# A change to a kernel

A Trainium2 kernel in raw Bass. Each change is traced through the code before it is run; then its result is given, and at the end why.

## The inputs

From the reference program:

~~~python
kernel_name = 'mk_decoder_preln_d1_seqx_r4_75b89a'
~~~

The reference program's inputs, by name, type and shape:

~~~text
x: float32 [4, 512, 512]
ctx_1024: float32 [4, 512, 256]
L0_attn_Wq: float32 [512, 2048]
L0_attn_Wk: float32 [512, 128]
L0_attn_Wv: float32 [512, 128]
L0_attn_Wo: float32 [2048, 512]
L0_xattn_in_proj_w: float32 [512, 256]
L0_xattn_conv_w: float32 [512, 1, 4]
L0_xattn_conv_b: float32 [512]
L0_xattn_x_proj_w: float32 [48, 512]
L0_xattn_dt_proj_w: float32 [512, 16]
L0_xattn_dt_proj_b: float32 [512]
L0_xattn_A_log: float32 [512, 16]
L0_xattn_D: float32 [512]
L0_ffn_gate_w: float32 [32, 512]
L0_ffn_gate_bias: float32 [32]
L0_ffn_fc1_w: float32 [256, 512]
L0_ffn_fc2_w: float32 [512, 256]
L0_ffn_w1: float32 [32, 256, 256]
L0_ffn_w2: float32 [32, 256, 256]
L0_ffn_shared_up_w: float32 [1024, 512]
L0_ffn_shared_down_w: float32 [512, 1024]
~~~

## The kernel

This version passes the check below. Parts that the changes do not touch are left out, as marked.

~~~python
from contextlib import ExitStack
import concourse.bass as bass
from concourse import mybir
F32 = mybir.dt.float32
F32R = mybir.dt.float32r
ACT = mybir.ActivationFunctionType
ALU = mybir.AluOpType
AX_X = mybir.AxisListType.X
P = 128
T = 512
HI, LO = 0, 1
XK_KHI, XK_KLO, XK_ROWS = 8, 9, 10
DT, DTU, Y0 = 0, 1, 2
EPS = 1e-5
class Dims:
    def __init__(self, x, ctx_in, wq, wk, in_proj, xproj, dtproj, a_log, w1):
        self.B, _, self.D = x.shape
        self.C = ctx_in.shape[2]
        self.HD = wk.shape[1]
        self.H = wq.shape[1] // self.HD
        self.KT = self.D // P
        self.CT = self.C // P
        self.ST = T // P
        self.R = dtproj.shape[1]
        self.N = a_log.shape[1]
        self.E, self.I, self.L = w1.shape
def split_matmul(pe, out, lhs_hi, lhs_lo, rhs_hi, rhs_lo, start, stop):
    pe.matmul(out, lhs_hi, rhs_hi, start=start, stop=False)
    pe.matmul(out, lhs_hi, rhs_lo, start=False, stop=False)
    return pe.matmul(out, lhs_lo, rhs_hi, start=False, stop=stop)
def split_matmuls(pe, out, lhs, rhs):
    n = len(lhs)
    for k in range(n):
        last = split_matmul(pe, out, *lhs[k], *rhs[k], k == 0, k == n - 1)
    return last
def layer_norm(dve, chain, n0, src, dst, stats, mv, sc, var_ok, std_ok, std_count, done):
    tiles = src.shape[1]
    for s in range(tiles):
        dve.bn_stats(stats[:, s], src[:, s]).then_inc(chain, 1)
    for s in range(tiles):
        dve.wait_ge(chain, n0 + s + 1)
        dve.bn_aggr(mv[:, s], stats[:, s]).then_inc(chain, 1)
    n = n0 + 2 * tiles
    dve.wait_ge(chain, n)
    dve.tensor_scalar(sc[:, 0], mv[:, :, 1], EPS, None, ALU.add).then_inc(var_ok, 1)
    dve.wait_ge(std_ok, std_count)
    dve.reciprocal(sc[:, 2], sc[:, 1]).then_inc(chain, 1)
    dve.wait_ge(chain, n + 1)
    dve.tensor_tensor(sc[:, 3], sc[:, 0], sc[:, 2], ALU.mult).then_inc(chain, 1)
    dve.wait_ge(chain, n + 2)
    dve.tensor_tensor(sc[:, 4], sc[:, 1], sc[:, 3], ALU.add).then_inc(chain, 1)
    dve.wait_ge(chain, n + 3)
    dve.tensor_scalar(sc[:, 3], sc[:, 4], 0.5, None, ALU.mult).then_inc(chain, 1)
    dve.wait_ge(chain, n + 4)
    dve.reciprocal(sc[:, 5], sc[:, 3]).then_inc(chain, 1)
    dve.wait_ge(chain, n + 5)
# ... lines 57 to 63 stand in the diff
        ps = lambda n: ctx.enter_context(nc.psum_tensor(n, [P, T], F32))
        ident = g.ident
        wraw = sb("wraw", [P, KT, HD * 2])
        wk_sp = sb("wk_sp", [P, 2, KT, HD], F32R)
        wv_sp = sb("wv_sp", [P, 2, KT, HD], F32R)
        wi_nat = sb("wi_nat", [P, KT, dm.C])
        wi_t = sb("wi_t", [P, CT, dm.D])
        xp_nat = sb("xp_nat", [R + 2 * N, dm.D])
        xp_t = sb("xp_t", [P, KT, R + 2 * N])
        dp_nat = sb("dp_nat", [P, KT, R])
        dp_t = sb("dp_t", [R, dm.D])
        cw = sb("cw", [P, KT, 4])
        cb = sb("cb", [P, KT])
        db = sb("db", [P, KT])
        dsk = sb("dsk", [P, KT])
        alog = sb("alog", [P, KT, N])
# ... lines 80 to 85 stand in the diff
        mv = sb("mv", [P, ST, 2])
        sc = sb("sc", [P, 6, ST])
        xk = sb("xk", [P, XK_ROWS, T], F32R)
# ... lines 89 to 93 left out
        acc = sb("acc", [P, KT, T])
# ... lines 95 to 100 left out
        mam = sb("mam", [P, 3, KT, T])
        tpx = [ps("tpx0"), ps("tpx1")]
        cps, kps, vps, mps = ps("cps"), ps("kps"), ps("vps"), ps("mps")
# ... lines 104 to 116 stand in the diff
            sp.sem_inc(xk_st, 16)
            sp.sem_inc(v_st, 16)
            sp.sem_inc(mam_st, 16)
            sp.sem_inc(bc_st, 32)
            sp.sem_inc(wq_st, 32)
            sp.dma_start(x_nat[:], x[0].rearrange("(s p) f -> p s f", p=P)).then_inc(x_in, 16)
            sp.dma_start(c_nat[:], ctx_in[0].rearrange("(s p) f -> p s f", p=P)).then_inc(c_in, 16)
            for dst, src in ((wi_nat[:], in_proj.rearrange("(k p) c -> p k c", p=P)), (xp_nat[:], xproj),
                             (dp_nat[:], dtproj.rearrange("(k p) r -> p k r", p=P)),
                             (wraw[:, :, 0:HD], Wk.rearrange("(k p) d -> p k d", p=P)),
                             (wraw[:, :, HD:2 * HD], Wv.rearrange("(k p) d -> p k d", p=P)),
                             (cw[:], conv_w.rearrange("(k p) o j -> p k (o j)", p=P)),
                             (cb[:], conv_b.rearrange("(k p) -> p k", p=P)),
                             (db[:], dt_b.rearrange("(k p) -> p k", p=P)),
# ... lines 131 to 137 stand in the diff
                sp.wait_ge(wq_h, b + 1)
# ... lines 139 to 144 stand in the diff
                sp.wait_ge(k_lo, b + 2)
                sp.dma_start(scr.xk[b], xk[:].bitcast(F32)).then_inc(xk_st, 16)
                sp.wait_ge(xd_ok, b + 1)
                for two in range(2):
                    sp.dma_start(bc_v[b, two], xdbl[R + two * N:R + (two + 1) * N, :]).then_inc(bc_st, 16)
                sp.wait_ge(dtu_ok, b + 2)
                sp.wait_ge(y0_ok, b * 4 + 4)
                sp.dma_start(scr.mam[b], mam[:]).then_inc(mam_st, 16)
            for b in range(B - 1):
                weights(b)
                sp.wait_ge(xn_ok, b * 4 + 4)
                sp.dma_start(x_nat[:], x[b + 1].rearrange("(s p) f -> p s f", p=P)).then_inc(x_in, 16)
                sp.wait_ge(c_ps, b * 2 + 2)
                sp.dma_start(c_nat[:], ctx_in[b + 1].rearrange("(s p) f -> p s f", p=P)).then_inc(c_in, 16)
                stores(b)
# ... lines 160 to 165 stand in the diff
            sp.wait_ge(bc_st, 32 * B + 32)
        @block.gpsimd
        def _(pool):
            pool.sem_inc(cor_ok, 1)
            pool.sem_inc(dt_ok, 1)
            pool.sem_inc(dtu_ok, 1)
            pool.memset(ident[:], 0.0).then_inc(ident0, 1)
            pool.memset(x_pad[:, :, 0:3], 0.0).then_inc(zpad, 1)
            pool.wait_ge(ident0, 1)
            pool.affine_select(out=ident[:], in_=ident[:], compare_op=ALU.not_equal, fill=1.0, base=0,
                               pattern=[[-1, P]], channel_multiplier=1).then_inc(ident1, 1)
# ... lines 177 to 182 stand in the diff
                pool.wait_ge(cor_ok, b + 2)
                pool.wait_ge(mam_st, b * 16 + 16)
                pool.tensor_tensor(mam[:, DT], vraw[:], ew[:], ALU.add).then_inc(dt_ok, 1)
                pool.wait_ge(dt_ok, b + 2)
                pool.wait_ge(u_ok, b * 4 + 4 + 4)
                pool.tensor_tensor(mam[:, DTU], mam[:, DT], u[:], ALU.mult).then_inc(dtu_ok, 1)
        @block.scalar
        def _(act):
# ... lines 191 to 195 left out
            act.copy(wi_t[:, 0], tpx[0][:]).then_inc(w_sb, 1)
            act.wait_ge(w_tp, 2)
            act.copy(wi_t[:, 1], tpx[1][:]).then_inc(w_sb, 1)
            act.wait_ge(w_tp, 3)
            act.copy(xp_t[:], cps[:, 0:KT * (R + 2 * N)]).then_inc(w_sb, 1)
            act.wait_ge(w_tp, 4)
            act.copy(dp_t[:], kps[0:R, :]).then_inc(w_sb, 1)
# ... lines 203 to 208 stand in the diff
                    if k == 0:
                        act.wait_ge(xk_st, b * 16 + 16)
                    act.wait_ge(tpx_ps, b * 4 + k + 1 + 4)
                    act.copy(xk[:, k], tpx[k % 2][:]).then_inc(xk_hi, 1)
                for k in range(CT):
                    act.wait_ge(c_ps, b * 2 + k + 1)
                    act.copy(c_t[:, k], cps[:]).then_inc(ct_ok, 1)
                for e in range(KT):
                    act.wait_ge(x_ps, b * 4 + e + 1)
                    act.wait_ge(conv, b * 16 + 13 + e)
                    act.copy(x_pad[:, e, 3:3 + T], xps[e % 2][:]).then_inc(xpad_ok, 1)
                act.wait_ge(k_ps, b + 1)
                act.copy(xk[:, XK_KHI], kps[:]).then_inc(k_hi, 1)
                act.wait_ge(v_ps, b * 2 + 1)
                act.copy(v_t[:], vps[:]).then_inc(v_sb, 1)
                act.wait_ge(v_ps, b * 2 + 2)
                act.wait_ge(v_st, b * 16 + 16)
                act.copy(v_nat[:], vps[:]).then_inc(v_sb, 1)
                for e in range(KT):
                    if e == 0:
                        act.wait_ge(m_ps, b * 5 + 1)
                        act.wait_ge(dtu_ok, b + 1)
                    act.wait_ge(conv, b * 16 + 12 + e + 1 + 16)
                    act.activation(u[:, e], acc[:, e], ACT.Silu).then_inc(u_ok, 1)
                act.wait_ge(m_ps, b * 5 + 1 + 5)
                act.wait_ge(bc_st, b * 32 + 32)
                act.copy(xdbl[:], mps[0:R + 2 * N, :]).then_inc(xd_ok, 1)
                act.wait_ge(av, b + 1)
                act.activation(ea[:], ea[:], ACT.Exp).then_inc(e_ok, 1)
                act.wait_ge(e_ok, b + 1)
                act.wait_ge(r_ok, b + 1)
                act.activation(el[:], ea[:], ACT.Ln, bias=1.0).then_inc(l_ok, 1)
                act.wait_ge(mam_st, b * 16 + 16)
# ... lines 242 to 304 left out
        def _(pe):
# ... lines 306 to 322 left out
            with pe.Fori(0, B) as b:
# ... lines 324 to 346 left out
                split_matmuls(pe, kps[:], [(wk_sp[:, HI, k], wk_sp[:, LO, k]) for k in range(KT)], rhs).then_inc(k_ps, 1)
                pe.wait_ge(v_sb, b * 2 + 1)
                split_matmuls(pe, vps[:], [(wv_sp[:, HI, k], wv_sp[:, LO, k]) for k in range(KT)], rhs).then_inc(v_ps, 1)
# ... lines 350 to 354 left out
                pe.wait_ge(dv, b * 4 + 1)
# ... lines 356 to 358 left out
                pe.wait_ge(xd_ok, b + 1)
                for e in range(KT):
# ... lines 361 to 728 stand in the diff
    with ExitStack() as ctx:
        sb = lambda n, s, d=F32: ctx.enter_context(nc.sbuf_tensor(n, s, d))
        ident = g.ident
        up_n = sb("up_n", [P, SJ, dm.D])
        dn_n = sb("dn_n", [P, KT, S])
        f1_n = sb("f1_n", [P, LT, dm.D])
        f2_n = sb("f2_n", [P, KT, L])
        gt_n = sb("gt_n", [E, dm.D])
        wps = [ctx.enter_context(nc.psum_tensor(f"wps{i}", [P, T], F32)) for i in range(4)]
        gt_in, f1_in, f2_in, up_in, dn_in, w_ps, w_hi, w_lo = [
            ctx.enter_context(nc.semaphore("w_" + n)) for n in "gt_in f1_in f2_in up_in dn_in w_ps w_hi w_lo".split()]
# ... lines 740 to 781 left out
def gate_route_shared(nc, dm, g, gate_bias, scr):
    B, KT, ST, E, L, S = dm.B, dm.KT, dm.ST, dm.E, dm.L, dm.S
    LT, SJ = L // P, S // P
    G, TOPG, TOPK, ROUTED = 4, 2, 8, 2.5
# ... lines 786 to 788 left out
        sb = lambda n, s, d=F32: ctx.enter_context(nc.sbuf_tensor(n, s, d))
# ... lines 790 to 1030 left out
def routed_experts(nc, dm, g, w1, w2, scr):
    E, I, L, B = dm.E, dm.I, dm.L, dm.B
# ... lines 1033 to 1037 left out
    with ExitStack() as ctx:
        sb = lambda n, s, d=F32: ctx.enter_context(nc.sbuf_tensor(n, s, d))
# ... lines 1040 to 1045 left out
        rc = sb("rc", [P, 2, T])
# ... lines 1047 to 1052 left out
        (wt_ps, w_hi, w_lo, z_ps, r_ok, c_ok, h_ok, hh_ok, hl_ok, y_ps, ye_hi, ye_lo) = [
            ctx.enter_context(nc.semaphore("e_" + n)) for n in names]
# ... lines 1055 to 1183 left out
def routed_output(nc, dm, g, scr, out):
    B, ST, LT = dm.B, dm.ST, dm.L // P
    with ExitStack() as ctx:
        part = ctx.enter_context(nc.sbuf_tensor("part", [P, B, ST, T], F32))
        ops = [ctx.enter_context(nc.psum_tensor(f"o{i}", [P, T], F32)) for i in range(4)]
        o_ps, o_ok, o_st = [ctx.enter_context(nc.semaphore("o_" + n)) for n in "ps ok st".split()]
        p_in = [ctx.enter_context(nc.semaphore(f"o_in{b}")) for b in range(B)]
        block = ctx.enter_context(nc.Block())
        @block.sync
        def _(sp):
            for b in range(B):
                sp.dma_start(part[:, b], scr.part[b]).then_inc(p_in[b], 16)
            for b in range(B):
                sp.wait_ge(o_ok, (b + 1) * ST)
                sp.dma_start(out[b].rearrange("(s p) f -> p s f", p=P), part[:, b]).then_inc(o_st, 16)
            sp.wait_ge(o_st, 16 * B)
        @block.tensor
        def _(pe):
            for n in range(B * ST):
# ... lines 1203 to 1205 left out
                split_matmuls(pe, ops[n % 4][:], [(g.yl[:, HI, l, c], g.yl[:, LO, l, c]) for l in range(LT)],
                              [(g.fc2_t[:, HI, l], g.fc2_t[:, LO, l]) for l in range(LT)]).then_inc(o_ps, 1)
        @block.vector
        def _(dve):
            for n in range(B * ST):
# ... lines 1211 to 1214 left out
                dve.tensor_tensor(part[:, b, s], part[:, b, s], ops[n % 4][:], ALU.add).then_inc(o_ok, 1)
class Held:
    pass
class Scratch:
    pass
def program(nc, a, out):
    dm = Dims(a["x"], a["ctx_1024"], a["L0_attn_Wq"], a["L0_attn_Wk"], a["L0_xattn_in_proj_w"], a["L0_xattn_x_proj_w"],
              a["L0_xattn_dt_proj_w"], a["L0_xattn_A_log"], a["L0_ffn_w1"])
    dm.S = a["L0_ffn_shared_up_w"].shape[0]
# ... lines 1224 to 1229 stand in the diff
    scr.bc = dram("bc", [dm.B, dm.N, 2, T])
    scr.x1 = dram("x1", [dm.B, P, dm.ST, dm.D])
    scr.part = dram("part", [dm.B, P, dm.ST, dm.D])
    scr.cw = dram("cw", [dm.E, dm.B * T])
    scr.y = dram("y", [dm.B, P, dm.KT, T])
    with ExitStack() as ctx:
        g = Held()
# ... lines 1237 to 1245 stand in the diff
        with ExitStack() as shared:
            held = lambda n, s: shared.enter_context(nc.sbuf_tensor(n, s, F32R))
# ... lines 1248 to 1250 left out
            g.dn_t = held("dn_t", [P, 2, dm.S // P, dm.D])
# ... lines 1252 to 1254 left out
        g.yl = ctx.enter_context(nc.sbuf_tensor("yl", [P, 2, dm.L // P, dm.B * T], F32R))
# ... lines 1256 to 1274 left out
~~~

## The check

Each version is built for the chip and then run in the instruction-level simulator with its race detector on. The run must end, and the outputs must be finite and agree with the reference within bounds. A version can fail by a data race, a semaphore race, a deadlock, NaN or inf, wrong values, a read of memory that it has not written, or a refusal by the build. The simulator fills memory that was never written with NaN and refuses most reads of bytes that still belong to an earlier tile.

## Change 1, to the kernel above

~~~diff
--- before.py
+++ after.py
@@ -57,7 +57,7 @@
     for s in range(tiles):
         done(dve.tensor_scalar(dst[:, s], src[:, s], mv[:, s, 0:1], sc[:, 5, s:s + 1], ALU.subtract, ALU.mult))
     return n + 5
-def prepare(nc, dm, g, x, ctx_in, Wq, Wk, Wv, in_proj, conv_w, conv_b, xproj, dtproj, dt_b, a_log, d_skip, scr):
+def prepare(nc, dm, g, x, ctx_in, Wq, Wk, Wv, Wo, in_proj, conv_w, conv_b, xproj, dtproj, dt_b, a_log, d_skip, scr):
     B, KT, ST, CT, N, R, H, HD = dm.B, dm.KT, dm.ST, dm.CT, dm.N, dm.R, dm.H, dm.HD
     with ExitStack() as ctx:
         sb = lambda n, s, d=F32: ctx.enter_context(nc.sbuf_tensor(n, s, d))
@@ -80,6 +80,8 @@
         wq_in = sb("wq_in", [P, H * HD])
         wq_hi = sb("wq_hi", [P, H * HD], F32R)
         wq_lo = sb("wq_lo", [P, H * HD], F32R)
+        wo_in = sb("wo_in", [P, H // B, dm.D])
+        wo_sp = sb("wo_sp", [P, H // B, 2, dm.D], F32R)
         x_nat = sb("x_nat", [P, ST, T])
         xn = sb("xn", [P, ST, T])
         stats = sb("stats", [P, ST, 6])
@@ -104,13 +106,15 @@
         xps = [ps("xps0"), ps("xps1")]
         names = ("w_in wq_ld wq_h wq_l wq_st ident0 ident1 w_tp w_sb w_spl zpad a_ok x_in c_in xn_ok var_ok "
                  "std_ok tpx_ps xk_hi xk_lo k_ps k_hi k_lo v_ps v_sb c_ps ct_ok x_ps xpad_ok conv u_ok m_ps "
-                 "xd_ok dv av e_ok l_ok w_ok r_ok cor_ok dt_ok dtu_ok y0_ok chain xk_st v_st mam_st bc_st lmin").split()
+                 "xd_ok dv av e_ok l_ok w_ok r_ok cor_ok dt_ok dtu_ok y0_ok chain xk_st v_st mam_st bc_st lmin wo_ld wo_h wo_l wo_st").split()
         (w_in, wq_ld, wq_h, wq_l, wq_st, ident0, ident1, w_tp, w_sb, w_spl, zpad, a_ok, x_in, c_in, xn_ok, var_ok,
          std_ok, tpx_ps, xk_hi, xk_lo, k_ps, k_hi, k_lo, v_ps, v_sb, c_ps, ct_ok, x_ps, xpad_ok, conv, u_ok, m_ps,
          xd_ok, dv, av, e_ok, l_ok, w_ok, r_ok, cor_ok, dt_ok, dtu_ok, y0_ok, chain, xk_st, v_st, mam_st,
-         bc_st, lmin) = [ctx.enter_context(nc.semaphore("p_" + n)) for n in names]
+         bc_st, lmin, wo_ld, wo_h, wo_l, wo_st) = sems = [nc.alloc_semaphore("p_" + n) for n in names]
+        ctx.callback(nc.clear_and_free_semaphores, sems)
         block = ctx.enter_context(nc.Block())
         bc_v = scr.bc.rearrange("b n two t -> b two n t")
+        wo_v = scr.wo.rearrange("(b h) p two f -> b p h two f", b=B)
         wq_v = scr.wq.rearrange("h p two k c -> k two p h c")
         @block.sync
         def _(sp):
@@ -131,7 +135,10 @@
                              (dsk[:], d_skip.rearrange("(k p) -> p k", p=P)),
                              (alog[:], a_log.rearrange("(k p) n -> p k n", p=P))):
                 sp.dma_start(dst, src, allow_slow_non_contiguous=True).then_inc(w_in, 16)
+            sp.sem_inc(wo_st, 16)
             def weights(b):
+                sp.wait_ge(wo_st, b * 16 + 16)
+                sp.dma_start(wo_in[:], Wo.rearrange("(b h p) f -> b p h f", p=P, b=B)[b]).then_inc(wo_ld, 16)
                 sp.wait_ge(wq_st, b * 32 + 32)
                 sp.dma_start(wq_in[:], Wq.rearrange("(k p) n -> k p n", p=P)[b]).then_inc(wq_ld, 16)
             def stores(b):
@@ -139,6 +146,8 @@
                 sp.dma_start(wq_v[b, HI], wq_hi[:].bitcast(F32).rearrange("p (h c) -> p h c", c=HD)).then_inc(wq_st, 16)
                 sp.wait_ge(wq_l, b + 1)
                 sp.dma_start(wq_v[b, LO], wq_lo[:].bitcast(F32).rearrange("p (h c) -> p h c", c=HD)).then_inc(wq_st, 16)
+                sp.wait_ge(wo_l, b + 1)
+                sp.dma_start(wo_v[b], wo_sp[:].bitcast(F32)).then_inc(wo_st, 16)
                 sp.wait_ge(v_sb, b * 2 + 3)
                 sp.dma_start(scr.v[b], v_nat[:]).then_inc(v_st, 16)
                 sp.wait_ge(xk_lo, b * 4 + 4 + 2)
@@ -160,6 +169,7 @@
             weights(B - 1)
             stores(B - 1)
             sp.wait_ge(wq_st, 32 * B + 32)
+            sp.wait_ge(wo_st, 16 * B + 16)
             sp.wait_ge(mam_st, 16 * B + 16)
             sp.wait_ge(xk_st, 16 * B + 16)
             sp.wait_ge(v_st, 16 * B + 16)
@@ -177,6 +187,8 @@
             with pool.Fori(0, B) as b:
                 pool.wait_ge(wq_h, b + 1)
                 pool.tensor_tensor(wq_lo[:], wq_in[:], wq_hi[:].bitcast(F32), ALU.subtract).then_inc(wq_l, 1)
+                pool.wait_ge(wo_h, b + 1)
+                pool.tensor_tensor(wo_sp[:, :, LO], wo_in[:], wo_sp[:, :, HI].bitcast(F32), ALU.subtract).then_inc(wo_l, 1)
                 pool.wait_ge(lmin, b + 1)
                 pool.tensor_tensor(ew[:], ea[:], ew[:], ALU.subtract).then_inc(cor_ok, 1)
                 pool.wait_ge(r_ok, b + 2)
@@ -203,6 +215,9 @@
             act.wait_ge(w_in, 160)
             act.activation(alog[:], alog[:], ACT.Exp).then_inc(a_ok, 1)
             with act.Fori(0, B) as b:
+                act.wait_ge(wo_ld, b * 16 + 16)
+                act.wait_ge(wo_st, b * 16 + 16)
+                act.copy(wo_sp[:, :, HI], wo_in[:]).then_inc(wo_h, 1)
                 act.wait_ge(var_ok, b + 1)
                 act.activation(sc[:, 1], sc[:, 0], ACT.Sqrt).then_inc(std_ok, 1)
                 for k in range(KT):
@@ -361,368 +376,355 @@
                     if e:
                         pe.wait_ge(dv, b * 4 + e + 1)
                     pe.matmul(mps[:], dp_t[:, e * P:e * P + P], xdbl[0:R, :], start=True, stop=True).then_inc(m_ps, 1)
-def attention_and_scan(nc, dm, g, x, Wo, scr):
+def attention_and_scan(nc, dm, g, x, scr):
     B, KT, ST, N, H, HD = dm.B, dm.KT, dm.ST, dm.N, dm.H, dm.HD
     GH = 4
+    STEPS = GH * ST
     TPB = H // GH
     TURNS = B * TPB
     NG = N // TPB
     PIECES = NG * KT
     SCALE = float(HD) ** -0.5
-    RING = 4
+    DA, HB, ADD_LAG = 4, 8, 4
+    T_LAG, V_LAG = 5, 6
+    OUT0 = V_LAG
+    PROJECT = {0: [(1, 0)], 1: [(1, 1)], 2: [(1, 2), (1, 3)], 5: [(2, 0), (2, 1)], 6: [(2, 2), (2, 3)],
+               10: [(3, k) for k in range(KT)], 12: [(4, 0)], 13: [(4, 1)], 14: [(4, 2), (4, 3)]}
+    Q_OUT = {3: 1, 7: 2, 11: 3, 15: 4}
+    SCANS = [1, 1, 1, 0, 0, 1, 2, 2, 2, 2, 1, 0, 1, 1, 1, 0]
+    FIRST_SCAN = [sum(SCANS[:i]) for i in range(STEPS + 1)]
     with ExitStack() as ctx:
         sb = lambda n, s, d=F32: ctx.enter_context(nc.sbuf_tensor(n, s, d))
         ps = lambda n: ctx.enter_context(nc.psum_tensor(n, [P, T], F32))
         ident = g.ident
         xk_s = sb("xk_s", [P, 2, XK_ROWS, T], F32R)
         wq_s = sb("wq_s", [P, GH, 2, KT, HD], F32R)
-        wo_s = sb("wo_s", [P, 2, GH, dm.D])
+        wo_s = sb("wo_s", [P, GH, 2, dm.D], F32R)
         v_s = sb("v_s", [P, T])
         q_s = sb("q_s", [P, 2, 2, T], F32R)
         p_s = sb("p_s", [P, 2, ST, T])
         pt_s = sb("pt_s", [P, 2, T])
-        o_s = sb("o_s", [P, GH, T])
-        xa = sb("xa", [P, 2, ST, T])
-        mam_s = sb("mam_s", [P, 2, 3, KT, T])
-        d_a = sb("d_a", [P, RING, T])
-        hb = sb("hb", [P, RING, T])
+        o_s = sb("o_s", [P, GH, 2, T], F32R)
+        xa = sb("xa", [P, ST, T])
+        mam_s = sb("mam_s", [P, 3, KT, T])
+        d_a = sb("d_a", [P, DA, T])
+        hb = sb("hb", [P, HB, T])
         bcs = sb("bcs", [P, 2, 2, T])
-        nmax = sb("nmax", [P, GH * ST])
-        rsum = sb("rsum", [P, GH * ST])
-        rinv = sb("rinv", [P, GH * ST])
+        nmax = sb("nmax", [P, STEPS])
+        rsum = sb("rsum", [P, STEPS])
+        rinv = sb("rinv", [P, STEPS])
         qps, ops = ps("qps"), ps("ops")
         sps = [ps("sps0"), ps("sps1")]
         tps = [ps("tps0"), ps("tps1")]
         ups = [ps("ups0"), ps("ups1")]
-        names = ("xk_in v_in wo_in x_in mam_in q_ps q_hi q_lo s_ps smax p_exp rc p_nrm t_ps pt_sb pv o_sb out_ps acc "
-                 "m_da m_dbu m_scan m_prod m_add x1_st y_st").split()
-        (xk_in, v_in, wo_in, x_in, mam_in, q_ps, q_hi, q_lo, s_ps, smax, p_exp, rc, p_nrm, t_ps, pt_sb, pv, o_sb,
-         out_ps, acc, m_da, m_dbu, m_scan, m_prod, m_add, x1_st, y_st) = [
+        names = ("xk_in wo_in x_in q_ps q_hi q_lo s_ps smax p_exp rc p_nrm t_ps pt_sb pv o_hi o_lo out_ps acc "
+                 "m_da m_dbu m_scan m_prod m_add x1_st").split()
+        (xk_in, wo_in, x_in, q_ps, q_hi, q_lo, s_ps, smax, p_exp, rc, p_nrm, t_ps, pt_sb, pv, o_hi, o_lo,
+         out_ps, acc, m_da, m_dbu, m_scan, m_prod, m_add, x1_st) = [
             ctx.enter_context(nc.semaphore("a_" + n)) for n in names]
-        wq_in = [ctx.enter_context(nc.semaphore(f"a_wq_in{j}")) for j in range(GH)]
-        bc_in = [ctx.enter_context(nc.semaphore(f"a_bc_in{j}")) for j in range(2)]
+        several = lambda n, m: [ctx.enter_context(nc.semaphore(f"a_{n}{j}")) for j in range(m)]
+        wq_in, bc_in, v_in = several("wq_in", GH), several("bc_in", 2), several("v_in", ST)
+        dt_in, y_in, y_st = several("dt_in", KT), several("y_in", KT), several("y_st", KT)
         block = ctx.enter_context(nc.Block())
-        PLAN = [2, 5, 3, 3, 3]
-        FIRST = [sum(PLAN[:i]) for i in range(5)]
-        def part(i):
-            return range(FIRST[i], FIRST[i] + PLAN[i])
         @block.sync
         def _(sp):
             def load_xk(b):
                 sp.dma_start(xk_s[:, b % 2].bitcast(F32), scr.xk[b]).then_inc(xk_in, 16)
             def load_wq(G):
                 sp.dma_start(wq_s[:, G % GH].bitcast(F32), scr.wq[G % H]).then_inc(wq_in[G % GH], 16)
+            def load_wo(it):
+                h0 = it % TPB * GH
+                sp.dma_start(wo_s[:].bitcast(F32), scr.wo[h0:h0 + GH].rearrange("h p two f -> p h two f"))\
+                    .then_inc(wo_in, 16)
             def load_bc(n):
                 sp.dma_start(bcs[:, n % 2], scr.bc[n // N, n % N].rearrange("(o t) c -> o t c", o=1)
                              .to_broadcast([P, 2, T])).then_inc(bc_in[n % 2], 16)
-            def load_mam(b):
-                sp.dma_start(mam_s[:, b % 2], scr.mam[b]).then_inc(mam_in, 16)
-            def load_x(b):
-                sp.dma_start(xa[:, b % 2], x[b].rearrange("(s p) f -> p s f", p=P)).then_inc(x_in, 16)
-            def load_wo(it):
-                h0 = it % TPB * GH
-                sp.dma_start(wo_s[:, it % 2], Wo[h0 * HD:(h0 + GH) * HD, :].rearrange("(h p) f -> p h f", p=P))\
-                    .then_inc(wo_in, 16)
+            def load_dt(b, k):
+                sp.dma_start(mam_s[:, DT:DTU + 1, k], scr.mam[b, :, DT:DTU + 1, k]).then_inc(dt_in[k], 16)
+            def load_y(b, k):
+                sp.dma_start(mam_s[:, Y0, k], scr.mam[b, :, Y0, k]).then_inc(y_in[k], 16)
+            def store_y(b, k):
+                sp.dma_start(scr.y[b, :, k], mam_s[:, Y0, k]).then_inc(y_st[k], 16)
+            def load_v(b, t):
+                sp.dma_start(v_s[:, t * P:t * P + P], scr.v[b, :, t * P:t * P + P]).then_inc(v_in[t], 16)
             load_wq(0)
             load_xk(0)
             load_bc(0)
-            load_mam(0)
-            for G in range(1, GH):
+            for k in range(KT):
+                load_dt(0, k)
+            load_wq(1)
+            load_bc(1)
+            for k in range(KT):
+                load_y(0, k)
+            for G in range(2, GH):
                 load_wq(G)
-            load_bc(1)
-            sp.dma_start(v_s[:], scr.v[0]).then_inc(v_in, 16)
-            load_x(0)
+            for t in range(ST):
+                load_v(0, t)
+            sp.wait_ge(q_ps, 1)
+            load_wq(GH)
+            load_wo(0)
+            sp.dma_start(xa[:], x[0].rearrange("(s p) f -> p s f", p=P)).then_inc(x_in, 16)
             for it in range(TURNS):
+                b = it // TPB
+                new = it % TPB == 0
                 for j in range(GH):
                     G = it * GH + j
+                    if new and j == 0 and b:
+                        for k in range(KT):
+                            sp.wait_ge(m_scan, it * PIECES - KT + k + 1 + DA)
+                            load_dt(b, k)
+                        for k in range(KT):
+                            sp.wait_ge(m_add, it * PIECES - KT + k + 1 + HB)
+                            store_y(b - 1, k)
+                        for k in range(KT):
+                            sp.wait_ge(y_st[k], 16 * b)
+                            load_y(b, k)
                     if 2 <= G + 1 < TURNS * NG:
                         sp.wait_ge(m_prod, G * KT)
                         load_bc(G + 1)
-                    if G + GH < B * H:
-                        sp.wait_ge(q_ps, G + 1)
-                        load_wq(G + GH)
-                    if j == 0 and it:
-                        sp.wait_ge(pv, G * ST + 2)
-                        sp.dma_start(v_s[:], scr.v[it // TPB]).then_inc(v_in, 16)
-                    b = it // TPB
-                    if j == 1:
-                        if it >= 2:
-                            sp.wait_ge(out_ps, (it - 1) * ST + 4)
-                            sp.wait_ge(wo_in, it * 16)
+                    if G + 1 + GH < B * H:
+                        sp.wait_ge(q_ps, G + 2)
+                        load_wq(G + 1 + GH)
+                    if new and j == 1:
+                        if b:
+                            for t in range(ST):
+                                sp.wait_ge(pv, it * STEPS - ST + t + 1 + 2)
+                                load_v(b, t)
+                        if b + 1 < B:
+                            if b:
+                                sp.wait_ge(s_ps, it * STEPS + 8)
+                                sp.wait_ge(xk_in, 16 * (b + 1))
+                            load_xk(b + 1)
+                    if j == 2 and it:
+                        sp.wait_ge(out_ps, it * ST + 4)
                         load_wo(it)
-                    if it % TPB == 0 and j == 1 and b + 1 < B:
-                        if b:
-                            sp.wait_ge(s_ps, it * GH * ST + 8)
-                            sp.wait_ge(xk_in, 16 * (b + 1))
-                        load_xk(b + 1)
-                    if it % TPB == 0 and j == 2 and b:
+                    if j == 3 and new and b:
                         sp.wait_ge(acc, it * ST + 2)
-                        sp.dma_start(scr.x1[b - 1], xa[:, (b - 1) % 2]).then_inc(x1_st, 16)
-                        sp.wait_ge(m_add, it * PIECES + 4)
-                        sp.dma_start(scr.y[b - 1], mam_s[:, (b - 1) % 2, Y0]).then_inc(y_st, 16)
-                    if it % TPB == 0 and j == 3 and b + 1 < B:
-                        if b:
-                            sp.wait_ge(x1_st, 16 * b)
-                            sp.wait_ge(x_in, 16 * (b + 1))
-                        load_x(b + 1)
-                        if b:
-                            sp.wait_ge(y_st, 16 * b)
-                            sp.wait_ge(mam_in, 16 * (b + 1))
-                        load_mam(b + 1)
-            sp.wait_ge(m_add, TURNS * PIECES + 4)
-            sp.dma_start(scr.y[B - 1], mam_s[:, (B - 1) % 2, Y0]).then_inc(y_st, 16)
+                        sp.dma_start(scr.x1[b - 1], xa[:]).then_inc(x1_st, 16)
+                        sp.wait_ge(x1_st, 16 * b)
+                        sp.dma_start(xa[:], x[b].rearrange("(s p) f -> p s f", p=P)).then_inc(x_in, 16)
+            for k in range(KT):
+                sp.wait_ge(m_add, TURNS * PIECES - KT + k + 1 + HB)
+                store_y(B - 1, k)
             sp.wait_ge(acc, TURNS * ST + 2)
-            sp.dma_start(scr.x1[B - 1], xa[:, (B - 1) % 2]).then_inc(x1_st, 16)
+            sp.dma_start(scr.x1[B - 1], xa[:]).then_inc(x1_st, 16)
             sp.wait_ge(x1_st, 16 * B)
-            sp.wait_ge(y_st, 16 * B)
+            for k in range(KT):
+                sp.wait_ge(y_st[k], 16 * B)
+        class Turn:
+            def __init__(self, it, g4, g16, first=False, final=False, tail=False):
+                self.it, self.g4, self.g16, self.first, self.final, self.tail = it, g4, g16, first, final, tail
+            def has(self, i):
+                return not (self.first and i < 0) and not (self.tail and i >= 0) and not (self.final and i >= STEPS)
         def turns(eng, body):
-            body(0, 0, 0, 0, 0, True, False)
-            with eng.Fori(1, TURNS) as it:
-                body(it, eng.snap(it * GH), eng.snap(it * PIECES), eng.snap(it // TPB % 2),
-                     eng.snap((it - 1) // TPB % 2), False, False)
-            body(TURNS, TURNS * GH, TURNS * PIECES, 0, (TURNS - 1) // TPB % 2, False, True)
+            body(Turn(0, 0, 0, first=True))
+            with eng.Fori(1, TURNS - 1) as it:
+                body(Turn(it, eng.snap(it * GH), eng.snap(it * STEPS)))
+            body(Turn(TURNS - 1, (TURNS - 1) * GH, (TURNS - 1) * STEPS, final=True))
+            body(Turn(TURNS, TURNS * GH, TURNS * STEPS, tail=True))
         @block.tensor
         def _(pe):
             pe.sem_inc(s_ps, 8)
             pe.sem_inc(t_ps, 8)
             pe.sem_inc(pv, 2)
             pe.sem_inc(out_ps, 4)
-            def project(it, g4, slot, j):
-                pe.wait_ge(wq_in[j], it * 16 + 16)
-                pe.wait_ge(q_lo, g4 + (j + 1))
-                if j == 0:
-                    pe.wait_ge(xk_in, it // TPB * 16 + 16)
-                split_matmuls(pe, qps[:], [(wq_s[:, j, HI, k], wq_s[:, j, LO, k]) for k in range(KT)],
-                              [(xk_s[:, slot, k], xk_s[:, slot, 4 + k]) for k in range(KT)]).then_inc(q_ps, 1)
-            def scores(g4, g16, slot, j, s):
-                i = j * ST + s
+            def project(u, slot, j, k):
+                if k == 0:
+                    pe.wait_ge(wq_in[j % GH], (u.it + j // GH) * 16 + 16)
+                    pe.wait_ge(q_lo, u.g4 + (j + 1))
+                last = split_matmul(pe, qps[:], wq_s[:, j % GH, HI, k], wq_s[:, j % GH, LO, k], xk_s[:, slot, k],
+                                    xk_s[:, slot, 4 + k], k == 0, k == KT - 1)
+                if k == KT - 1:
+                    last.then_inc(q_ps, 1)
+            def scores(u, slot, i):
+                j, s = divmod(i, ST)
                 if s == 0:
-                    pe.wait_ge(q_lo, g4 + (j + 2))
-                pe.wait_ge(p_exp, g16 + (i + 1))
+                    pe.wait_ge(q_lo, u.g4 + (j + 2))
+                pe.wait_ge(p_exp, u.g16 + (i + 1))
                 c = slice(s * P, s * P + P)
                 split_matmul(pe, sps[s % 2][:], q_s[:, j % 2, HI, c], q_s[:, j % 2, LO, c], xk_s[:, slot, XK_KHI],
                              xk_s[:, slot, XK_KLO], True, True).then_inc(s_ps, 1)
-            def transpose(g16, j, t):
-                i = j * ST + t
+            def transpose(u, i):
+                j, t = i // ST, i % ST
                 if t == 0:
-                    pe.wait_ge(p_nrm, g16 + (j * ST + ST))
-                pe.wait_ge(pt_sb, g16 + (i + 1))
+                    pe.wait_ge(p_nrm, u.g16 + (i + ST))
+                pe.wait_ge(pt_sb, u.g16 + (i + 1))
                 for s in range(ST):
                     last = pe.transpose(tps[t % 2][:, s * P:s * P + P], p_s[:, j % 2, s, t * P:t * P + P], ident[:])
                 last.then_inc(t_ps, 1)
-            def values(it, g4, g16, j, t):
-                i = j * ST + t
+            def values(u, i):
+                j, t = i // ST, i % ST
+                if j % GH == 0:
+                    pe.wait_ge(v_in[t], (u.it + j // GH) // TPB * 16 + 16)
                 if t == 0:
-                    if j == 0:
-                        pe.wait_ge(v_in, it * 16 + 16)
-                    pe.wait_ge(o_sb, g4 + (j + 1))
-                pe.wait_ge(pt_sb, g16 + (i + 3))
+                    pe.wait_ge(o_lo, u.g4 + (j + 1))
+                pe.wait_ge(pt_sb, u.g16 + (i + 3))
                 pe.matmul(ops[:], v_s[:, t * P:t * P + P], pt_s[:, t % 2], start=t == 0, stop=t == ST - 1)\
                     .then_inc(pv, 1)
-            def output(it, g4, g16, s):
+            def output(u, s):
                 if s == 0:
-                    pe.wait_ge(o_sb, g4 + 1)
-                    pe.wait_ge(wo_in, it * 16)
-                pe.wait_ge(acc, g4 + (s - ST + 1))
-                for h in range(GH):
-                    last = pe.matmul(ups[s % 2][:], o_s[:, h, s * P:s * P + P], wo_s[:, (it - 1) % 2, h],
-                                     start=h == 0, stop=h == GH - 1)
-                last.then_inc(out_ps, 1)
-            def body(it, g4, g16, slot, prev, first, last):
-                if not last:
-                    project(it, g4, slot, 0)
-                if not first:
-                    for t in range(ST):
-                        transpose(g16, -1, t)
-                        if t:
-                            values(it, g4, g16, -1, t - 1)
-                    values(it, g4, g16, -1, ST - 1)
-                if not last:
-                    project(it, g4, slot, 1)
-                for s in range(ST):
-                    if not last:
-                        scores(g4, g16, slot, 0, s)
-                    if not first:
-                        output(it, g4, g16, s)
-                if last:
-                    return
-                for j in range(1, GH):
-                    for s in range(ST):
-                        scores(g4, g16, slot, j, s)
-                        transpose(g16, j - 1, s)
-                        if s:
-                            values(it, g4, g16, j - 1, s - 1)
-                    values(it, g4, g16, j - 1, ST - 1)
-                    if j + 1 < GH:
-                        project(it, g4, slot, j + 1)
+                    pe.wait_ge(o_lo, u.g4 + 1)
+                    pe.wait_ge(wo_in, u.it * 16)
+                pe.wait_ge(acc, u.g4 + (s - ST + 1))
+                c = slice(s * P, s * P + P)
+                split_matmuls(pe, ups[s % 2][:], [(o_s[:, h, HI, c], o_s[:, h, LO, c]) for h in range(GH)],
+                              [(wo_s[:, h, HI], wo_s[:, h, LO]) for h in range(GH)]).then_inc(out_ps, 1)
+            def body(u):
+                if u.first:
+                    pe.wait_ge(xk_in, 16)
+                    for k in range(KT):
+                        project(u, 0, 0, k)
+                if not u.tail:
+                    slot = u.it // TPB % 2
+                    slot = slot if u.first or u.final else pe.snap(slot)
+                    after = (u.it + 1) // TPB % 2
+                    after = after if u.first or u.final else pe.snap(after)
+                for i in range(STEPS):
+                    if u.has(i):
+                        scores(u, slot, i)
+                    if u.has(i - T_LAG):
+                        transpose(u, i - T_LAG)
+                    for j, k in PROJECT.get(i, ()):
+                        if u.has(j * ST) and not u.tail:
+                            if j == GH and k == 0:
+                                pe.wait_ge(xk_in, (u.it + 1) // TPB * 16 + 16)
+                            project(u, after if j == GH else slot, j, k)
+                    if u.has(i - V_LAG):
+                        values(u, i - V_LAG)
+                    if not u.first and OUT0 <= i < OUT0 + ST:
+                        output(u, i - OUT0)
             turns(pe, body)
         @block.scalar
         def _(act):
             act.sem_inc(p_exp, 2)
             act.sem_inc(pt_sb, 2)
-            act.sem_inc(o_sb, 1)
-            def q_high(g4, g16, j):
-                act.wait_ge(q_ps, g4 + (j + 1))
-                act.wait_ge(s_ps, g16 + (j * ST + 4))
+            def q_high(u, j):
+                act.wait_ge(q_ps, u.g4 + (j + 1))
+                act.wait_ge(s_ps, u.g16 + (j * ST + 4))
                 act.activation(q_s[:, j % 2, HI], qps[:], ACT.Copy, scale=SCALE).then_inc(q_hi, 1)
-            def exps(g16, j, s):
-                i = j * ST + s
+            def exps(u, i):
+                j, s = divmod(i, ST)
                 if s == 0:
-                    act.wait_ge(t_ps, g16 + (j * ST + 4))
-                act.wait_ge(smax, g16 + (i + 1))
+                    act.wait_ge(t_ps, u.g16 + (i + 4))
+                act.wait_ge(smax, u.g16 + (i + 1))
                 act.activation(p_s[:, j % 2, s], sps[s % 2][:], ACT.Exp, bias=nmax[:, i:i + 1],
                                accum_out=rsum[:, i:i + 1]).then_inc(p_exp, 1)
-            def pt_out(g16, j, t):
-                i = j * ST + t
-                act.wait_ge(t_ps, g16 + (i + 1 + 8))
-                act.wait_ge(pv, g16 + (i + 1))
-                act.copy(pt_s[:, t % 2], tps[t % 2][:]).then_inc(pt_sb, 1)
-            def o_out(g4, g16, j):
-                if j == 0:
-                    act.wait_ge(out_ps, g4 + 4)
-                act.wait_ge(pv, g16 + (j * ST + ST + 2))
-                act.copy(o_s[:, j % GH], ops[:]).then_inc(o_sb, 1)
-            def decay(it, g16, slot, k):
-                if k == 0:
-                    act.wait_ge(mam_in, it // TPB * 16 + 16)
-                act.wait_ge(m_scan, g16 + (k + 1))
-                n = it % TPB * NG + k // KT
-                act.activation(d_a[:, k % RING], mam_s[:, slot, DT, k % KT], ACT.Exp,
+            def pt_out(u, i):
+                act.wait_ge(t_ps, u.g16 + (i + 1 + 8))
+                act.wait_ge(pv, u.g16 + (i + 1))
+                act.copy(pt_s[:, i % 2], tps[i % 2][:]).then_inc(pt_sb, 1)
+            def o_high(u, j):
+                act.wait_ge(out_ps, u.g4 + j // GH * ST + 4)
+                act.wait_ge(pv, u.g16 + (j * ST + ST + 2))
+                act.copy(o_s[:, j % GH, HI], ops[:]).then_inc(o_hi, 1)
+            def decay(u, k):
+                if k < KT:
+                    act.wait_ge(dt_in[k], u.it // TPB * 16 + 16)
+                act.wait_ge(m_scan, u.g16 + (k + 1))
+                n = u.it % TPB * NG + k // KT
+                act.activation(d_a[:, k % DA], mam_s[:, DT, k % KT], ACT.Exp,
                                scale=g.a_neg[:, n, k % KT:k % KT + 1]).then_inc(m_da, 1)
-            def body(it, g4, g16, slot, prev, first, last):
-                pieces = [iter(part(i)) if not last else iter(()) for i in range(5)]
-                def decays(i, n=1):
-                    for k in range(n):
-                        m = next(pieces[i], None)
-                        if m is not None:
-                            decay(it, g16, slot, m)
-                if not last:
-                    q_high(g4, g16, 0)
-                if not first:
-                    for t in range(ST):
-                        pt_out(g16, -1, t)
-                        if t % 2 == 0:
-                            decays(0)
-                    o_out(g4, g16, -1)
-                decays(0, 9)
-                if last:
-                    return
-                q_high(g4, g16, 1)
-                decays(1)
-                for s in range(ST):
-                    exps(g16, 0, s)
-                    decays(1)
-                for j in range(1, GH):
-                    for s in range(ST):
-                        pt_out(g16, j - 1, s)
-                        exps(g16, j, s)
-                        decays(1 + j)
-                    o_out(g4, g16, j - 1)
-                    if j + 1 < GH:
-                        q_high(g4, g16, j + 1)
+            def body(u):
+                if u.first:
+                    q_high(u, 0)
+                for i in range(STEPS):
+                    if i in Q_OUT and not u.tail and u.has(Q_OUT[i] * ST):
+                        q_high(u, Q_OUT[i])
+                    if i % ST == V_LAG % ST and u.has(i - V_LAG - ST):
+                        o_high(u, (i - V_LAG - ST) // ST)
+                    if not u.tail:
+                        for k in range(FIRST_SCAN[i], FIRST_SCAN[i + 1]):
+                            decay(u, k)
+                        exps(u, i)
+                    if u.has(i - T_LAG):
+                        pt_out(u, i - T_LAG)
             turns(act, body)
         @block.vector
         def _(dve):
             dve.sem_inc(q_lo, 1)
+            dve.sem_inc(o_lo, 1)
             dve.sem_inc(acc, 2)
-            dve.sem_inc(m_scan, 4)
-            def q_low(g4, j):
-                dve.wait_ge(q_hi, g4 + (j + 1))
+            dve.sem_inc(m_scan, DA)
+            def q_low(u, j):
+                dve.wait_ge(q_hi, u.g4 + (j + 1))
                 dve.scalar_tensor_tensor(q_s[:, j % 2, LO], qps[:], SCALE, q_s[:, j % 2, HI].bitcast(F32),
                                          ALU.mult, ALU.subtract).then_inc(q_lo, 1)
-            def row_max(g16, j, s):
-                i = j * ST + s
-                dve.wait_ge(s_ps, g16 + (i + 1 + 8))
-                dve.tensor_reduce(nmax[:, i:i + 1], sps[s % 2][:], axis=AX_X, op=ALU.max, negate=True).then_inc(smax, 1)
-            def normalise(g16, j, s):
-                i = j * ST + s
-                dve.wait_ge(p_exp, g16 + (i + 1 + 2))
-                dve.reciprocal(rinv[:, i:i + 1], rsum[:, i:i + 1]).then_inc(rc, 1)
-                dve.wait_ge(rc, g16 + (i + 1))
-                dve.tensor_scalar(p_s[:, j % 2, s], p_s[:, j % 2, s], rinv[:, i:i + 1], None, ALU.mult)\
-                    .then_inc(p_nrm, 1)
-            def add_out(it, g4, prev, s):
+            def row_max(u, i):
+                dve.wait_ge(s_ps, u.g16 + (i + 1 + 8))
+                dve.tensor_reduce(nmax[:, i:i + 1], sps[i % 2][:], axis=AX_X, op=ALU.max, negate=True).then_inc(smax, 1)
+            def normalise(u, i):
+                s = i % ST
+                dve.wait_ge(p_exp, u.g16 + (i + 1 + 2))
+                dve.reciprocal(rinv[:, i % STEPS:i % STEPS + 1], rsum[:, i % STEPS:i % STEPS + 1]).then_inc(rc, 1)
+                dve.wait_ge(rc, u.g16 + (i + 1))
+                dve.tensor_scalar(p_s[:, i // ST % 2, s], p_s[:, i // ST % 2, s], rinv[:, i % STEPS:i % STEPS + 1], None,
+                                  ALU.mult).then_inc(p_nrm, 1)
+            def o_low(u, j):
+                dve.wait_ge(o_hi, u.g4 + (j + 1))
+                dve.tensor_tensor(o_s[:, j % GH, LO], ops[:], o_s[:, j % GH, HI].bitcast(F32), ALU.subtract)\
+                    .then_inc(o_lo, 1)
+            def add_out(u, s):
                 if s == 0:
-                    dve.wait_ge(x_in, (it - 1) // TPB * 16 + 16)
-                dve.wait_ge(out_ps, g4 + (s + 1))
-                dve.wait_ge(acc, g4 + (s - ST + 2))
-                dve.tensor_tensor(xa[:, prev, s], ups[s % 2][:], xa[:, prev, s], ALU.add).then_inc(acc, 1)
-            def scan(g16, k):
-                dve.wait_ge(m_da, g16 + (k + 1))
-                dve.wait_ge(m_dbu, g16 + (k + 1))
-                dve.tensor_tensor_scan(hb[:, k % RING], d_a[:, k % RING], hb[:, k % RING], 0.0, ALU.mult, ALU.add)\
+                    dve.wait_ge(x_in, (u.it - 1) // TPB * 16 + 16)
+                dve.wait_ge(out_ps, u.g4 + (s + 1))
+                dve.wait_ge(acc, u.g4 + (s - ST + 2))
+                dve.tensor_tensor(xa[:, s], ups[s % 2][:], xa[:, s], ALU.add).then_inc(acc, 1)
+            def scan(u, k):
+                dve.wait_ge(m_da, u.g16 + (k + 1))
+                dve.wait_ge(m_dbu, u.g16 + (k + 1))
+                dve.tensor_tensor_scan(hb[:, k % HB], d_a[:, k % DA], hb[:, k % HB], 0.0, ALU.mult, ALU.add)\
                     .then_inc(m_scan, 1)
-            def times_c(g16, k):
-                dve.wait_ge(m_scan, g16 + (k + 1 + 4))
-                dve.tensor_tensor(hb[:, k % RING], hb[:, k % RING], bcs[:, k // KT % 2, 1], ALU.mult).then_inc(m_prod, 1)
-            def body(it, g4, g16, slot, prev, first, last):
-                pieces = [iter(part(i)) if not last else iter(()) for i in range(5)]
-                def scans(i, n=1):
-                    for k in range(n):
-                        m = next(pieces[i], None)
-                        if m is not None:
-                            scan(g16, m)
-                            if m or not first:
-                                times_c(g16, m - 1)
-                if not last:
-                    q_low(g4, 0)
-                scans(0, 9)
-                if last:
-                    times_c(g16, -1)
-                else:
-                    q_low(g4, 1)
-                scans(1)
-                for s in range(ST):
-                    if not last:
-                        row_max(g16, 0, s)
-                    scans(1)
-                    if not last and s:
-                        normalise(g16, 0, s - 1)
-                    if not first:
-                        add_out(it, g4, prev, s)
-                if last:
-                    return
-                normalise(g16, 0, ST - 1)
-                for j in range(1, GH):
-                    for s in range(ST):
-                        row_max(g16, j, s)
-                        scans(1 + j)
-                        if s:
-                            normalise(g16, j, s - 1)
-                    normalise(g16, j, ST - 1)
-                    if j + 1 < GH:
-                        q_low(g4, j + 1)
+            def times_c(u, k):
+                dve.wait_ge(m_scan, u.g16 + (k + 1 + DA))
+                dve.tensor_tensor(hb[:, k % HB], hb[:, k % HB], bcs[:, k // KT % 2, 1], ALU.mult).then_inc(m_prod, 1)
+            def body(u):
+                if u.first:
+                    q_low(u, 0)
+                if u.tail:
+                    normalise(u, -1)
+                    times_c(u, -1)
+                for i in range(STEPS):
+                    if i in Q_OUT and not u.tail and u.has(Q_OUT[i] * ST):
+                        q_low(u, Q_OUT[i])
+                    if not u.tail:
+                        row_max(u, i)
+                    if i % ST == V_LAG % ST and u.has(i - V_LAG - ST):
+                        o_low(u, (i - V_LAG - ST) // ST)
+                    if not u.tail:
+                        if u.has(i - 1):
+                            normalise(u, i - 1)
+                        for k in range(FIRST_SCAN[i], FIRST_SCAN[i + 1]):
+                            scan(u, k)
+                            if u.has(k - 1):
+                                times_c(u, k - 1)
+                    if not u.first and OUT0 <= i < OUT0 + ST:
+                        add_out(u, i - OUT0)
             turns(dve, body)
         @block.gpsimd
         def _(pool):
-            pool.sem_inc(m_add, 4)
-            def dbu(it, g16, slot, k):
-                if k == 0:
-                    pool.wait_ge(mam_in, it // TPB * 16 + 16)
+            pool.sem_inc(m_add, HB)
+            def dbu(u, k):
                 n = k // KT
+                if k < KT:
+                    pool.wait_ge(dt_in[k], u.it // TPB * 16 + 16)
                 if k % KT == 0:
-                    pool.wait_ge(bc_in[n % 2], it * (NG // 2 * 16) + (n // 2 + 1) * 16)
-                pool.wait_ge(m_add, g16 + (k + 1))
-                pool.tensor_tensor(hb[:, k % RING], mam_s[:, slot, DTU, k % KT], bcs[:, n % 2, 0], ALU.mult)\
-                    .then_inc(m_dbu, 1)
-            def add_y(g16, slot, k):
-                pool.wait_ge(m_prod, g16 + (k + 1))
-                pool.wait_ge(m_add, g16 + (k + 1))
-                y = mam_s[:, slot, Y0, k % KT]
-                pool.tensor_tensor(y, y, hb[:, k % RING], ALU.add).then_inc(m_add, 1)
-            def body(it, g4, g16, slot, prev, first, last):
-                for k in range(PIECES if not last else 2):
-                    if not last:
-                        dbu(it, g16, slot, k)
-                    if k >= 2:
-                        add_y(g16, slot, k - 2)
-                    elif not first:
-                        add_y(g16, prev, k - 2)
-            for b in range(B):
-                body(b * TPB, b * H, b * TPB * PIECES, b % 2, (b - 1) % 2, b == 0, False)
-                with pool.Fori(b * TPB + 1, (b + 1) * TPB) as it:
-                    body(it, None, pool.snap(it * PIECES), b % 2, b % 2, False, False)
-            body(TURNS, None, TURNS * PIECES, 0, (B - 1) % 2, False, True)
+                    pool.wait_ge(bc_in[n % 2], u.it * (NG // 2 * 16) + (n // 2 + 1) * 16)
+                pool.wait_ge(m_add, u.g16 + (k + 1))
+                pool.tensor_tensor(hb[:, k % HB], mam_s[:, DTU, k % KT], bcs[:, n % 2, 0], ALU.mult).then_inc(m_dbu, 1)
+            def add_y(u, k):
+                if 0 <= k < KT:
+                    pool.wait_ge(y_in[k], u.it // TPB * 16 + 16)
+                pool.wait_ge(m_prod, u.g16 + (k + 1))
+                pool.wait_ge(m_add, u.g16 + (k - KT + 1 + HB))
+                y = mam_s[:, Y0, k % KT]
+                pool.tensor_tensor(y, y, hb[:, k % HB], ALU.add).then_inc(m_add, 1)
+            def body(u):
+                for k in range(PIECES):
+                    if u.has(k):
+                        dbu(u, k)
+                    if u.has(k - ADD_LAG):
+                        add_y(u, k - ADD_LAG)
+            turns(pool, body)
 def transposed_weights(nc, dm, g, gate_w, fc1_w, fc2_w, up_w, down_w):
     KT, E, L, S = dm.KT, dm.E, dm.L, dm.S
     LT, SJ = L // P, S // P
@@ -1224,6 +1226,7 @@
     scr = Scratch()
     dram = lambda n, s, d=F32: nc.dram_tensor("s_" + n, s, d, kind="Internal").ap()
     scr.wq = dram("wq", [dm.H, P, 2, dm.KT, dm.HD])
+    scr.wo = dram("wo", [dm.H, P, 2, dm.D])
     scr.xk = dram("xk", [dm.B, P, XK_ROWS, T])
     scr.v = dram("v", [dm.B, P, T])
     scr.mam = dram("mam", [dm.B, P, 3, dm.KT, T])
@@ -1237,9 +1240,10 @@
         g.ident = ctx.enter_context(nc.sbuf_tensor("ident", [P, P], F32))
         g.a_neg = ctx.enter_context(nc.sbuf_tensor("a_neg", [P, dm.N, dm.KT], F32))
         prepare(nc, dm, g, a["x"], a["ctx_1024"], a["L0_attn_Wq"], a["L0_attn_Wk"], a["L0_attn_Wv"],
+                a["L0_attn_Wo"],
                 a["L0_xattn_in_proj_w"], a["L0_xattn_conv_w"], a["L0_xattn_conv_b"], a["L0_xattn_x_proj_w"],
                 a["L0_xattn_dt_proj_w"], a["L0_xattn_dt_proj_b"], a["L0_xattn_A_log"], a["L0_xattn_D"], scr)
-        attention_and_scan(nc, dm, g, a["x"], a["L0_attn_Wo"], scr)
+        attention_and_scan(nc, dm, g, a["x"], scr)
         held = lambda n, s: ctx.enter_context(nc.sbuf_tensor(n, s, F32R))
         g.fc2_t = held("fc2_t", [P, 2, dm.L // P, dm.D])
         g.xl = held("xl", [P, 2, dm.L // P, dm.B * T])
~~~

### Trace

Step 1. Hunks in order.
- `prepare` takes `Wo`; new `wo_in` (F32) and `wo_sp` (F32R); semaphores wo_ld, wo_h, wo_l, wo_st; all its semaphores now come from `nc.alloc_semaphore` with one clear callback.
- SP loads Wo and stores `scr.wo`; ACT writes HI; Pool writes LO.
- `attention_and_scan` is re-pipelined: `STEPS`, lags 5 and 6, single `xa`, `mam_s` and `wo_s`, `o_s` split into HI/LO, `hb` of 8 slots, per-channel dt/y semaphores, per-tile `v_in`.
- `program`: new DRAM `scr.wo`, and calls.

Step 2. Sizes. `weights(b)` indexes four k tiles by b, so B = KT = 4. SCANS sums to 16 = PIECES = STEPS; hence NG = 4. H = 16, N = 16 and TPB = 4 fit the loops, giving TURNS = 16. `wo_in[:]` is [P,4,512], matching `"(b h p) f -> b p h f"`[b]; `wo_v[b]` is [p,h,two,f], matching `wo_sp`.

Step 3. Does `prepare` still fit? Printed buffers: weights and transposes 25,600 B, small vectors 368, wq 24,576, wo 24,576, x_nat/xn 16,384, statistics 224, xk 20,480, acc 8,192, mam 24,576: 144,976 B. Eleven lines are left out. The names used later (c_nat, c_t, v_t, v_nat, x_pad, u, xdbl, vraw, ew, ea, el) would be about 63,536 B; ident and a_neg add 768. That is near 209,280 B against about 208 KiB, the usable space that the Trainium skill's SBUF page gives. The hidden shapes are estimates, so this margin of about 3.5 KiB is a residual risk. Attention holds 40+16+16+2+8+16+4+16+8+24+8+16+8 = 182 KiB and eight PSUM banks, which fits.

Step 4. The Wo path. For b=0, `sem_inc(wo_st, 16)` lets the load go; ACT waits wo_ld 16 and wo_st 16, writes HI; Pool waits wo_h 1, writes LO; SP waits wo_l 1 and stores, wo_st 32. For b=1 the load waits 32, so Pool's read of `wo_in` and the store's read of `wo_sp` are over. Pool's operands are SBUF only. Could ACT waiting on wo_ld at the head of b+1 starve SP? `weights(b+1)` follows `stores(b)`, whose printed waits count iteration b work only (`dtu_ok, b + 2` has a seed of 1). The final `wo_st` wait is 80 = 16+4·16. Closed.

Step 5. Semaphore clearing. The callback is pushed before `block`, so the block exits first and the clears follow. How the callback orders itself against the next phase is not printed.

Step 6. The PE/ACT/DVE loop, step i. Scores(i) waits p_exp i+1, seed 2: exp(i-2) has released `sps[i%2]`. Exp(4m) waits t_ps i+4, seed 8: transpose(i-5), the last reader of that `p_s` half. Transpose(4j) at step 4j+5 waits p_nrm 4j+4: normalise(4j+3) runs at DVE step 4j+4. pt_out(i) waits pv i+1, seed 2: values(i-2). Values(i) waits pt_sb i+3: pt_out(i). With i=-5, j=-2 and `j % 2` is 0, head 2's half. These match in the first, middle and tail turns.

Step 7. q. Project(1) ends at PE step 2, q_high(1) at ACT step 3, scores(4) at step 4. Project(2) ends at 6, read at 7; project(3) at 10, read at 11; project(4) at 14, read at 15. Each project waits q_lo g4+j+1 (seed 1), meaning q_low(j-1), so `qps` is free. q_high(4) needs s_ps g16+20, scores through 11: head 2, same half. On the final turn `has(16)` is false for PE, ACT and DVE alike.

Step 8. `o_s` and `ops`. o_high(-1) at step 6 waits pv g16+2, meaning values(-1) of step 5; o_low(-1) waits o_hi, so the two engines never share `ops`; values(0) waits o_lo g4+1. Output(0) waits the same g4+1. o_high(0) at step 10 waits out_ps g4+4, all four outputs of this turn; o_high(-1) waits g4, the previous turn's. `ups[s%2]`: acc g4+s-3, seed 2, is add_out(s-2). `o_low` has one PSUM input.

Step 9. The scan. Decay(k) waits m_scan k+1, seed 4: scan(k-4). dbu(k) waits m_add k+1, seed 8: add_y(k-8), the earlier user of `hb[k%8]`. add_y waits add_y(k-4), the same `Y0` column. Tail: DVE issues times_c(-1), Pool add_y(-4..-1).

Step 10. Single `mam_s` at a batch change, it=4. load_dt(1,k) waits m_scan 64-4+k+1+4: scan 60+k, after its decay and dbu. store_y waits m_add for piece 60+k, and load_y waits y_st. Can store_y(3) deadlock? It needs add_y(-1), hence times_c(-1), which follows scan(0), which needs decay(0) and dbu(0). Those need the dt loads, issued first, and bc 16, issued at the previous turn's j=3. Pool reaches add_y(-1) at k=3 before any wait on y_in. No cycle.

Step 11. v at the same turn. Values(0) at PE step 6 waits the new v_in. SP's j=1 first waits m_prod 64+4, i.e. times_c(3), behind scan(4) at DVE step 6. That needs row_max(6), whose scores(6) are issued before values(0); o_low(-1), from values(-1); and bc 17, sent at j=0. Next q_ps 4it+3 needs project(2), whose last parts at step 6 precede `values` in `body`. Then pv for values(-4..-1) is already met, and load_v goes. No cycle, though only the order inside `body` makes it so.

Step 12. Other loads. load_wq(G+5) waits q_ps G+2, project(G+1), its slot's last reader. load_wo(it) waits out_ps it·4+4; output waits it·16, loads 0..it-1. load_bc(G+1) waits m_prod 4G, the whole of group G-1. load_xk(b+1) waits all scores of the previous turn. x1: acc it·4+2, store, x1_st, then reload; add_out at it+1 waits b·16+16. Each of these semaphores has one transfer in flight at a time, as the Trainium skill's DMA page asks.

Step 13. Numerics. Output uses a three-term HI/LO product for each of four heads, start only on the first, into its own bank; the open `qps` group has its own bank, so no other first matmul clears its bits.

Step 14. Nothing failed. The riskiest access is the v reload beside values(0), closed by `project` preceding `values` in PE's `body` and by `sp.wait_ge(pv, it * STEPS - ST + t + 1 + 2)`. What remains is the tight `prepare` space and the unprinted clear. A pass is the forecast.

Verdict before the run: it passes the check (chance of passing: 78 in 100).

### Result

The version failed with a semaphore race.

~~~text
SemaphoreRace: SP (I-710) increments semaphore 124:a_wq_in0 from 0 to 16 but is not ordered after Pool (I-706), which cleared it: on hardware the increment may land before that and be discarded.
~~~

## Trying a fix

The message says that Pool's I-706 cleared semaphore 124 and that SP's I-710 raises it from 0 to 16 as `a_wq_in0` with nothing ordering the two. That increment fits `load_wq(0)`, the first DMA in the SP block of `attention_and_scan`. The change took the semaphores of `prepare` from `nc.alloc_semaphore` and pushed `ctx.callback(nc.clear_and_free_semaphores, sems)` before the block. On unwinding the block ends first, then Pool clears and the numbers are freed for the `a_` semaphores. SP needs no wait before that DMA, so its increment can precede the clear and be lost. A repair that keeps the clear must finish it before reuse. The old `ctx.enter_context(nc.semaphore(...))` handed over at this same boundary and passed; no other printed line uses the callback.

~~~diff
--- before.py
+++ after.py
@@ -111,6 +111,5 @@
          std_ok, tpx_ps, xk_hi, xk_lo, k_ps, k_hi, k_lo, v_ps, v_sb, c_ps, ct_ok, x_ps, xpad_ok, conv, u_ok, m_ps,
          xd_ok, dv, av, e_ok, l_ok, w_ok, r_ok, cor_ok, dt_ok, dtu_ok, y0_ok, chain, xk_st, v_st, mam_st,
-         bc_st, lmin, wo_ld, wo_h, wo_l, wo_st) = sems = [nc.alloc_semaphore("p_" + n) for n in names]
-        ctx.callback(nc.clear_and_free_semaphores, sems)
+         bc_st, lmin, wo_ld, wo_h, wo_l, wo_st) = [ctx.enter_context(nc.semaphore("p_" + n)) for n in names]
         block = ctx.enter_context(nc.Block())
         bc_v = scr.bc.rearrange("b n two t -> b two n t")
~~~

The semaphores of `prepare` are again released by the scoped form that passed before, where SP's first DMA of the next phase was also `load_wq(0)` with no wait ahead. All 54 names, the four for Wo included, stay within the 256 on the core, of which some are reserved, and SBUF is unchanged. The risks are that the scoped exit was ordered only by circumstance, and that the race hid a fault in the new attention pipeline. Its counts recheck clean, so a pass is likely. Chance of passing: 86 in 100.

The patched version stopped with an error in the simulator.

~~~text
RuntimeError: Attempt to update semaphore #151 e_cw_in0 but uncleared and last updated by p_wo_l
~~~

### A second try, on top of the first

The first try removed the reported race, but its patch fell short. The new message says that semaphore 151, now `e_cw_in0`, was last updated by `p_wo_l` and never cleared. So the scoped form hands numbers back without clearing them. The new phases need more of them: `prepare` holds 54 instead of 50 and `attention_and_scan` 46 instead of 32, 18 more in all. Likely the supply of untouched numbers runs out and the experts phase, whose list is partly left out, draws an old one. The explicit clear is therefore needed; its only fault was the missing order against the next phase. A repair keeps `clear_and_free_semaphores` and makes SP, PE, ACT and DVE wait for Pool past the clear, on a semaphore taken before `prepare`, outside the cleared set.

~~~diff
--- before.py
+++ after.py
@@ -111,5 +111,6 @@
          std_ok, tpx_ps, xk_hi, xk_lo, k_ps, k_hi, k_lo, v_ps, v_sb, c_ps, ct_ok, x_ps, xpad_ok, conv, u_ok, m_ps,
          xd_ok, dv, av, e_ok, l_ok, w_ok, r_ok, cor_ok, dt_ok, dtu_ok, y0_ok, chain, xk_st, v_st, mam_st,
-         bc_st, lmin, wo_ld, wo_h, wo_l, wo_st) = [ctx.enter_context(nc.semaphore("p_" + n)) for n in names]
+         bc_st, lmin, wo_ld, wo_h, wo_l, wo_st) = sems = [nc.alloc_semaphore("p_" + n) for n in names]
+        ctx.callback(nc.clear_and_free_semaphores, sems)
         block = ctx.enter_context(nc.Block())
         bc_v = scr.bc.rearrange("b n two t -> b two n t")
@@ -447,4 +448,5 @@
             def load_v(b, t):
                 sp.dma_start(v_s[:, t * P:t * P + P], scr.v[b, :, t * P:t * P + P]).then_inc(v_in[t], 16)
+            sp.wait_ge(g.cleared, 1)
             load_wq(0)
             load_xk(0)
@@ -524,4 +526,5 @@
         @block.tensor
         def _(pe):
+            pe.wait_ge(g.cleared, 1)
             pe.sem_inc(s_ps, 8)
             pe.sem_inc(t_ps, 8)
@@ -596,4 +599,5 @@
         @block.scalar
         def _(act):
+            act.wait_ge(g.cleared, 1)
             act.sem_inc(p_exp, 2)
             act.sem_inc(pt_sb, 2)
@@ -641,4 +645,5 @@
         @block.vector
         def _(dve):
+            dve.wait_ge(g.cleared, 1)
             dve.sem_inc(q_lo, 1)
             dve.sem_inc(o_lo, 1)
@@ -702,4 +707,5 @@
         @block.gpsimd
         def _(pool):
+            pool.sem_inc(g.cleared, 1)
             pool.sem_inc(m_add, HB)
             def dbu(u, k):
@@ -1239,4 +1245,5 @@
         g.ident = ctx.enter_context(nc.sbuf_tensor("ident", [P, P], F32))
         g.a_neg = ctx.enter_context(nc.sbuf_tensor("a_neg", [P, dm.N, dm.KT], F32))
+        g.cleared = ctx.enter_context(nc.semaphore("cleared"))
         prepare(nc, dm, g, a["x"], a["ctx_1024"], a["L0_attn_Wq"], a["L0_attn_Wk"], a["L0_attn_Wv"],
                 a["L0_attn_Wo"],
~~~

Pool raises `g.cleared` after its clear in program order, and the other four engines wait for 1 before their first use of any `a_` semaphore, so no increment can be discarded. Clearing gives 54 numbers back for one extra held. The second run reached the experts phase, so the attention values' order looks sound. The remaining risks are a number supply that is still short and output values not yet compared. Chance of passing: 77 in 100.

The patched version passed the check.

The run confirms that an explicit clear followed by a handshake passes; nothing was run on a chip. It cures the fault and gives up only the other engines' freedom to start before Pool's clear. The seven hunks of the second try were not tested singly. In the tries, "All 54 names" and "54 instead of 50" are false: `names` holds 53 against 49, and 53 come back; "18 more in all" holds. That the supply runs out remains a guess resting on left-out lines.

## Why change 1 failed

The rule that decides the case is stated by the first message: an increment that is to count after a clear of the same semaphore must be ordered after that clear. The Trainium skill's page "Trainium Architecture — The Big Picture" says engines run in parallel and synchronise only through semaphores, so Pool's place in its own stream binds no other engine.

Before the change no clear stood between these two phases. The second run shows that the scoped form leaves a number uncleared, so it was safe only while no later phase updated a number that `prepare` had used. The second rule follows: a number that its old owner leaves raised must be cleared before a new owner updates it. With the change that no longer held: the second message names such a number, 151. So the clear itself had to stay and only its order was missing. That the cause is the four more semaphores in `prepare` and the fourteen more in attention is likely, but not shown.

A chip could be harmed too: with the increment discarded, `pe.wait_ge(wq_in[j % GH], (u.it + j // GH) * 16 + 16)` would never be met, a hang (not run).

The trace in hindsight. Step 5 had the fault in hand and left it open; its sentences are true. It named the place, "the callback is pushed before `block`, so the block exits first and the clears follow", then set aside the clear's order against the next phase as not printed, and step 14 still took the v reload for the riskiest access and forecast a pass. The diff showed enough to suspect it: a clear runs on some engine, no printed line orders the other engines after it, and SP's first DMA waits on nothing. Neither step asked why the scoped form had been replaced; the second run answers that.

Step 3 left space as a risk; the patched version, which adds no buffer, passed the build, so it fits. The sums listed in step 3 do add to 144,976 B; the first of them, 25,600 B, takes R = 16, from the printed shape of `L0_xattn_dt_proj_w`. Step 12's claim that each semaphore has one transfer in flight is about the attention transfers it lists and holds for them; `w_in`, `wq_st` and `bc_st` in `prepare` lie outside it. The other steps reached no fault in the patched version.

To carry over. When a change swaps scoped semaphores for hand-allocated ones cleared and freed between phases, check that the next phase's increments of a reused number, and its waits on one, are ordered after the clear on whichever engine makes them, above all a DMA queue that starts without a wait; and before taking the clear out, check whether a later phase reuses the numbers.
